# Score-maxima path reworked: one combined maxima buffer, a single reduction, an fp32 transpose, and the high/low fp16 split moved after it

A Trainium2 kernel in raw Bass, reviewed for correctness before it was run.

## The reference

~~~python
import numpy as np
import jax
import jax.numpy as jnp
def _softmax(x, axis=-1):
    return jax.nn.softmax(x, axis=axis)
def _gelu(x):
    return jax.nn.gelu(x, approximate=True)
def _silu(x):
    return jax.nn.silu(x)
def _sigmoid(x):
    return jax.nn.sigmoid(x)
def _layernorm(x, axis=-1, eps=1e-05):
    m = jnp.mean(x, axis=axis, keepdims=True)
    v = jnp.var(x, axis=axis, keepdims=True)
    return (x - m) / jnp.sqrt(v + eps)
def _scatter_add(tgt, idx, src, axis=0):
    return tgt.at[idx].add(src)
def _segment_sum(src, seg, n):
    return jax.ops.segment_sum(src, seg, n)
kernel_name = 'mk_recurrent_d1_jaxref_r4_e15d0d'
def setup_inputs(seed: int=0):
    np.random.seed(seed)
    _w = jnp.asarray
    def _L0_attn_setup():
        import jax, jax.numpy as jnp
        import numpy as np
        import math
        N_EMBD = 256
        N_HEAD = 16
        HEAD_DIM = N_EMBD // N_HEAD
        BLOCK_SIZE = 512
        ROPE_BASE = 10000.0
        B, T = (4, 512)
        def _rope_cache(n_pos):
            theta = 1.0 / ROPE_BASE ** (jnp.arange(0, HEAD_DIM, 2, dtype=jnp.float32) / HEAD_DIM)
            idx_theta = jnp.arange(n_pos, dtype=jnp.float32)[:, None] * theta[None, :]
            return (jnp.cos(idx_theta), jnp.sin(idx_theta))
        def _apply_rope(x):
            cos, sin = _rope_cache(x.shape[1])
            cos = cos[None, :, None, :]
            sin = sin[None, :, None, :]
            xs = x.reshape(*x.shape[:-1], HEAD_DIM // 2, 2)
            x0, x1 = (xs[..., 0], xs[..., 1])
            out = jnp.stack([x0 * cos - x1 * sin, x1 * cos + x0 * sin], axis=-1)
            return out.reshape(x.shape)
        key = jax.random.key(seed)
        ks = jax.random.split(key, 5)
        x = jax.random.normal(ks[0], (B, T, N_EMBD), dtype=jnp.float32)
        s1 = 1.0 / math.sqrt(N_EMBD)
        W_attn = jax.random.uniform(ks[1], (N_EMBD, 3 * N_EMBD), jnp.float32, -s1, s1)
        b_attn = jax.random.uniform(ks[2], (3 * N_EMBD,), jnp.float32, -s1, s1)
        W_proj = jax.random.uniform(ks[3], (N_EMBD, N_EMBD), jnp.float32, -s1, s1)
        b_proj = jax.random.uniform(ks[4], (N_EMBD,), jnp.float32, -s1, s1)
        return {'x': x, 'W_attn': W_attn, 'b_attn': b_attn, 'W_proj': W_proj, 'b_proj': b_proj}
    _L0_attn_in = _L0_attn_setup()
    def _L0_ffn_setup():
        import jax, jax.numpy as jnp
        import numpy as np
        DIM = 256
        HIDDEN = 768
        SCALE = 1.0 / 127.0
        def _dequant(w_int, dtype):
            return w_int.astype(dtype) * jnp.asarray(SCALE, dtype)
        key = jax.random.key(seed)
        k_x, k_g, k_u, k_d = jax.random.split(key, 4)
        x = jax.random.normal(k_x, (4, 512, DIM), dtype=jnp.float32)
        w_gate = jax.random.randint(k_g, (HIDDEN, DIM), -127, 128, dtype=jnp.int32)
        w_up = jax.random.randint(k_u, (HIDDEN, DIM), -127, 128, dtype=jnp.int32)
        w_down = jax.random.randint(k_d, (DIM, HIDDEN), -127, 128, dtype=jnp.int32)
        return {'x': x, 'w_gate': w_gate, 'w_up': w_up, 'w_down': w_down}
    _L0_ffn_in = _L0_ffn_setup()
    _d = {'L0_attn_x': _L0_attn_in['x'], 'L0_attn_W_attn': _L0_attn_in['W_attn'], 'L0_attn_b_attn': _L0_attn_in['b_attn'], 'L0_attn_W_proj': _L0_attn_in['W_proj'], 'L0_attn_b_proj': _L0_attn_in['b_proj'], 'L0_ffn_w_gate': _L0_ffn_in['w_gate'], 'L0_ffn_w_up': _L0_ffn_in['w_up'], 'L0_ffn_w_down': _L0_ffn_in['w_down']}
    _x0 = _d['L0_attn_x']
    _d['L0_attn_x'] = jax.random.normal(jax.random.fold_in(jax.random.key(seed), 1), (8, 1024, 256), dtype=_x0.dtype)
    del _x0
    return _d
def reference(L0_attn_x, L0_attn_W_attn, L0_attn_b_attn, L0_attn_W_proj, L0_attn_b_proj, L0_ffn_w_gate, L0_ffn_w_up, L0_ffn_w_down):
    def _L0_attn_ref(x, W_attn, b_attn, W_proj, b_proj):
        import jax, jax.numpy as jnp
        import numpy as np
        import math
        N_EMBD = 256
        N_HEAD = 16
        HEAD_DIM = N_EMBD // N_HEAD
        BLOCK_SIZE = 512
        ROPE_BASE = 10000.0
        B, T = (4, 512)
        def _rope_cache(n_pos):
            theta = 1.0 / ROPE_BASE ** (jnp.arange(0, HEAD_DIM, 2, dtype=jnp.float32) / HEAD_DIM)
            idx_theta = jnp.arange(n_pos, dtype=jnp.float32)[:, None] * theta[None, :]
            return (jnp.cos(idx_theta), jnp.sin(idx_theta))
        def _apply_rope(x):
            cos, sin = _rope_cache(x.shape[1])
            cos = cos[None, :, None, :]
            sin = sin[None, :, None, :]
            xs = x.reshape(*x.shape[:-1], HEAD_DIM // 2, 2)
            x0, x1 = (xs[..., 0], xs[..., 1])
            out = jnp.stack([x0 * cos - x1 * sin, x1 * cos + x0 * sin], axis=-1)
            return out.reshape(x.shape)
        Bx, Tx, C = x.shape
        qkv = jnp.einsum('btc,cd->btd', x, W_attn) + b_attn
        q, k, v = jnp.split(qkv, 3, axis=2)
        q = q.reshape(Bx, Tx, N_HEAD, HEAD_DIM).transpose(0, 2, 1, 3)
        k = k.reshape(Bx, Tx, N_HEAD, HEAD_DIM).transpose(0, 2, 1, 3)
        v = v.reshape(Bx, Tx, N_HEAD, HEAD_DIM).transpose(0, 2, 1, 3)
        q = _apply_rope(q)
        k = _apply_rope(k)
        scale = 1.0 / math.sqrt(HEAD_DIM)
        att = jnp.einsum('bhqd,bhkd->bhqk', q, k) * scale
        causal = jnp.tril(jnp.ones((Tx, Tx), dtype=bool))
        att = jnp.where(causal[None, None], att, -jnp.inf)
        att = jax.nn.softmax(att, axis=-1)
        y = jnp.einsum('bhqk,bhkd->bhqd', att, v)
        y = y.transpose(0, 2, 1, 3).reshape(Bx, Tx, C)
        return jnp.einsum('btc,cd->btd', y, W_proj) + b_proj
    def _L0_ffn_ref(x, w_gate, w_up, w_down):
        import jax, jax.numpy as jnp
        import numpy as np
        DIM = 256
        HIDDEN = 768
        SCALE = 1.0 / 127.0
        def _dequant(w_int, dtype):
            return w_int.astype(dtype) * jnp.asarray(SCALE, dtype)
        wg = _dequant(w_gate, x.dtype)
        wu = _dequant(w_up, x.dtype)
        wd = _dequant(w_down, x.dtype)
        gate = jnp.einsum('bsd,hd->bsh', x, wg)
        up = jnp.einsum('bsd,hd->bsh', x, wu)
        h = jax.nn.silu(gate) * up
        return jnp.einsum('bsh,dh->bsd', h, wd)
    x = L0_attn_x
    xn = _layernorm(x, axis=-1)
    s = _L0_attn_ref(xn, L0_attn_W_attn, L0_attn_b_attn, L0_attn_W_proj, L0_attn_b_proj)
    g = _silu(_L0_ffn_ref(xn, L0_ffn_w_gate, L0_ffn_w_up, L0_ffn_w_down))
    x = x + s * g
    return x
_drawn_inputs = setup_inputs
def setup_inputs(seed=0):
    import zlib
    import numpy as np
    out = dict(_drawn_inputs(seed))
    spreads = {}
    factors = {}
    for name, (base, spread) in spreads.items():
        noise = np.random.default_rng([zlib.crc32(name.encode()), seed]).standard_normal(out[name].shape)
        drawn = base * np.exp(spread * noise) if base else spread * noise
        out[name] = jnp.asarray(drawn.astype(out[name].dtype))
    for name, factor in factors.items():
        out[name] = (out[name] * factor).astype(out[name].dtype)
    return out
~~~

## The kernel before

This version passed the check below.

Parts that the change does not touch are left out, as marked.

~~~python
import numpy as np
import concourse.bass as bass
from concourse import mybir
from contextlib import ExitStack
B, T, C, H, D, HID = 8, 1024, 256, 16, 16, 768
P = 128
TT = T // P
GROUPS, GH = 4, 4
STEPS = 9
MIXED = 2
CH = 512
PARTS = 3
MROW = PARTS * D
LOW_ROW = (2, 1)
TROW = MROW
MAXROW = TROW + TT
FAR = 65504.0
SIDE = 64
LEAD = 12
NST, NRING, NSET = 3, 4, 3
STACK_LOADS = 4
QK_BITS = 5
QK_SCALE = 4.0 ** QK_BITS
M_UNIT = 32768.0
QSCALE = 1.0 / 127.0
OUT_BITS = 4
OUT_UNIT = 2.0 ** OUT_BITS
EPS = 1e-5
NEG = -3.0e38
BLOCKS = [[(0, 0)], [(0, 1), (0, 3)], [(0, 2), (1, 6)], [(1, 4)], [(1, 5), (1, 7)], [(1, 0)], [(1, 1)], [(1, 2)], [(1, 3)]]
ITEMS = ('BF', 'EA', 'FF', 'FF', 'AE', 'AF', 'EA', 'EF', 'BF')
# ... lines 32 to 58 left out
SEGMENTS = item_segments()
TASKS = {
# ... lines 61 to 97 left out
SLOTS = GROUPS * STEPS
PRO_LN = [("LNS", p) for p in range(4)] + [("LNR",)] + [("LNA", tt) for tt in range(TT)]
FRONT = sorted([e for e, found in SEGMENTS.items() if all(t < 4 for t, _, _, _ in found)],
               key=lambda e: any(p for _, _, _, p in SEGMENTS[e]))
BACK = [e for e in SEGMENTS if e not in FRONT]
AHEAD = [(s, h) for s in range(STEPS, LEAD) for h in range(2)]
PRO_IN = [("TX", 0, 0), ("TX", 1, 0), ("TX", 0, 1), ("TX", 1, 1)]
PRO_QD = [("QD", 0, 0, 0), ("QD", 1, 0, 0)]
BESIDE = ([("QK", 0, which, c) for which in range(2) for c in range(2)]
# ... lines 107 to 115 left out
PRO_MX = ([("QD", 0, 1, 0)] + mx(FRONT[:1]) + [("QD", 1, 1, 0)] + mx(FRONT[1:2])
          + beside(mx(FRONT[2:]), [("QD", which, p, 1) for which in range(2) for p in range(2)], 1)
          + beside(mx(BACK + AHEAD[:1]), BESIDE, 2) + [("MT", 0)] + mx(AHEAD[1:]))
PRO = PRO_LN + PRO_IN + PRO_QD + PRO_MX
SUBS = [t for t in PRO if t[0] in ("QD", "QK")]
def maxima_at(kind, slot, half):
    return [("MX", slot, half)] if has_max(kind, slot) else []
EPI = [("YT", 3, 1), ("FT", 2), ("FT", 3), ("FP", 2), ("FP", 3)]
END_FROM = 16
END_TASKS = {
# ... lines 126 to 142 left out
PAIR = ("YG", "YR", "YB", "YC", "YN")
# ... lines 144 to 148 left out
                                  or task[0] in PAIR and task[1] == 1)
def tasks_at(kind, slot):
    found = [] if kind == "last" and slot >= END_FROM else TASKS.get(slot, [])
    found = found + END_TASKS.get(slot, []) * (kind == "last")
    return [t for t in found if not (kind == "first" and of_last(t)) and not (kind == "last" and of_next(t))]
def has_max(kind, slot):
    return kind != "last" or slot + LEAD < SLOTS
LAG = {
    "scalar": {"TX": 0, "QD": 0, "QK": 0, "UPG": 0, "UPU": 0, "V": 0, "DN": 0, "FT": 0, "FP": 0, "MT": 0},
    "vector": {"TX": 0, "QK": 0, "UPG": 0, "DN": 0, "FT": 0, "YT": 0, "LNS": 0, "BP": 0, "YR": 1},
    "gpsimd": {"LNR": 2, "LNA": 0, "XC": 1, "UPU": 2, "HI": 4, "LO": 4, "FP": 2, "FP_G": 2, "FP_X": 4, "YN": 1, "YH": 1, "YL": 2},
    "sync": {"QK": 2, "MT": 0, "FP": 5, "YS": 0, "YG": 0, "YB": 0, "YC": 1},
}
PART_OF = {"HI": "UPU", "LO": "UPU", "FP_G": "FP", "FP_X": "FP", "YH": "YN", "YL": "YN"}
def parts_at(engine, kind, slot, half):
    found = []
    for name, late in sorted(LAG[engine].items(), key=lambda item: -item[1]):
        at = 2 * slot + half - late
        if at >= 0 and at % 2 == 0:
# ... lines 168 to 184 left out
ORDER = {"pro": PRO, "epi": EPI}
# ... lines 186 to 208 left out
BANK = bank_uses()
HID_SCALE = 0.25 * OUT_UNIT * QSCALE ** 3
NEWTON = 3
SCALE_STEPS = 14
RSTD_STEPS = 2 + 4 * NEWTON
LN_EACH = 2 * TT + RSTD_STEPS
USES = [Tally(lambda k, t, b=b: [(t, name) for name in names_of(k, t) if BANK[k, t, name] == b])
        for b in range(NRING)]
BY = {name: Tally(lambda k, t, name=name: [t] if t[0] in name.split("+") else [])
# ... lines 218 to 260 left out
def build_program(nc, x, w_attn, b_attn, w_proj, b_proj, w_gate_t, w_up_t, w_down_t, rope_cos, rope_sin, out):
    fp32, bf16, fp16, i32 = mybir.dt.float32, mybir.dt.bfloat16, mybir.dt.float16, mybir.dt.int32
    ALU, ACT, AX = mybir.AluOpType, mybir.ActivationFunctionType, mybir.AxisListType
    sums_dram = nc.dram_tensor("sums_scratch", (2 * GH, T), fp32).ap()
    inv_dram = nc.dram_tensor("inv_scratch", (2 * GH, T), fp32).ap()
    parts_dram = nc.dram_tensor("parts_scratch", (2, 2, P, PARTS, T), fp16).ap()
    x_tiles = x.rearrange("b (t p) c -> b p t c", p=P)
    out_tiles = out.rearrange("b (t p) c -> b p t c", p=P)
    with ExitStack() as ctx:
        def sb(name, shape, dt):
            return ctx.enter_context(nc.sbuf_tensor(name, shape, dt))
        def sem(name):
            return ctx.enter_context(nc.semaphore(name))
# ... lines 274 to 286 left out
        b_low = sb("b_low", [P, 4], fp32)
        pick = sb("pick", [P, 2, P], fp32)
        low_at = sb("low_at", [P, 2, 2 * D], fp32)
        low = sb("low", [P, 2], fp32)
        warm = sb("warm", [P, 1], fp32)
        b_qk = sb("b_qk", [P, 4], fp32)
        b_vc = sb("b_vc", [P, 2], fp32)
        b_pr = sb("b_pr", [P, C], fp32)
        ident = sb("ident", [P, P], fp32)
        ident16 = sb("ident16", [P, P], fp16)
        tri = sb("tri", [P, CH], fp32)
        parts = sb("parts", [P, 2, 2, T], fp16)
        xn = sb("xn", [P, TT, C], fp32)
        xh = sb("xh", [P, 2, T], fp16)
        xl = sb("xl", [P, 2, T], fp16)
        xh1 = sb("xh1", [P, 2, CH], fp16)
        xl1 = sb("xl1", [P, 2, CH], fp16)
        q_st = sb("q_st", [P, GROUPS, 2, T], fp16)
        k_st = sb("k_st", [P, GROUPS, 2, T], fp16)
        v_pad = sb("v_pad", [P, TT, H, D + 1], fp32)
        pexp = sb("pexp", [P, NSET * GH, CH], fp32)
        yT = sb("yT", [P, 2, CH], fp32)
        yn = sb("yn", [P, TT, C], fp32)
        yp, rb = (yn[:, 4 * k:4 * k + 4, :].rearrange("p (q t) c -> p q (t c)", q=2) for k in range(2))
        ynT = sb("ynT", [P, 2, 2, 2, CH], fp16)
        ysum = sb("ysum", [P, 4 * D], fp32)
        yinv = sb("yinv", [P, 4 * D], fp32)
        w_pr16 = sb("w_pr16", [P, 2, 2, C], fp16)
        yrec = sb("yrec", [P, 4, 4 * GH], fp32)
        mx_a = sb("mx_a", [P, 2, 2, 2, TT], fp32)
        mx_b = sb("mx_b", [P, 2, 2, 2, TT // 2], fp32)
        mx_p = sb("mx_p", [P, 2, 2, 2, TT], fp16)
        mT = sb("mT", [2 * GH * TT, P], fp16)
        hT = sb("hT", [P, 2, HID // P, CH], fp16)
        th = sb("th", [P, 2, CH], fp32)
        ga = sb("ga", [P, 2, CH], fp32)
        ups = sb("ups", [P, 2, CH], fp32)
        hf = sb("hf", [P, 2, CH], fp32)
        g2 = sb("g2", [P, TT, C], fp32)
        cosb = g2[:, 0, :].rearrange("p (a n) -> p a n", a=2)
        sinb = g2[:, 1, :].rearrange("p (a n) -> p a n", a=2)
        xo = sb("xo", [P, 2, 2, C], fp32)
# ... lines 329 to 347 left out
        st = ctx.enter_context(nc.psum_tensor("st", [P, NST, CH], fp32))
        ring = ctx.enter_context(nc.psum_tensor("ring", [P, NRING, CH], fp32))
        acc = ctx.enter_context(nc.psum_tensor("acc", [P, CH], fp32))
# ... lines 351 to 382 left out
        ring_ready = [sem(f"ring_ready{b}") for b in range(NRING)]
        ring_free = [sem(f"ring_free{b}") for b in range(NRING)]
        qk_high = sem("qk_high")
        k_const = sem("k_const")
        scale_chain = sem("scale_chain")
        wmax_turned = sem("wmax_turned")
        nb_ready = sem("nb_ready")
        parts_out = [sem("q_parts_out"), sem("k_parts_out")]
        stack_in = [sem(f"stack_in{g}") for g in range(GROUPS)]
        mp_chain = sem("mp_chain")
        mrow_in = [sem(f"mrow_in{g}") for g in range(GROUPS)]
        st_ready = sem("st_ready")
        exp_done = sem("exp_done")
        tri_done = sem("tri_done")
        tri_ready = sem("tri_ready")
        pv_done = sem("pv_done")
        acc_out = sem("acc_out")
        yrec_ready = sem("yrec_ready")
        y_moved = [sem(f"y_moved{q}") for q in range(2)]
# ... lines 402 to 421 left out
        block = ctx.enter_context(nc.Block())
        def turn(eng, we, wo, cos, sin, tmp, chain, base=0, scale=None):
            for dst, a, b in ((tmp[0], we, cos), (tmp[1], wo, sin), (tmp[2], wo, cos), (tmp[3], we, sin)):
                if scale is None:
# ... lines 426 to 428 left out
            last.then_inc(chain, 1)
            eng.wait_ge(chain, base + 1)
            eng.tensor_tensor(we, tmp[0], tmp[1], ALU.subtract)
            return eng.tensor_tensor(wo, tmp[2], tmp[3], ALU.add)
        def wide(part, which, kt, cols):
            rows = w_wide[:, part, which, kt, :, :].rearrange("p q (a n) -> p (q a) n", a=2)[:, :, 0:MROW]
            return (rows.rearrange("p q (d r) -> p q d r", r=PARTS),
                    cols.rearrange("p (q d o) -> p q d o", o=1, d=D).broadcast_to([P, 4, D, PARTS]))
        def normalise(eng, tt):
            eng.tensor_scalar(xn[:, tt, :], xn[:, tt, :], lnv[:, tt, 0:1], rstd[:, tt:tt + 1],
                              ALU.subtract, ALU.mult).then_inc(xn_ready, 1)
        def rstd_steps(eng, kind, i, pause):
            base = LN_EACH * ln_number(kind, i) + 2 * TT
            def step(ins, k):
                ins.then_inc(ln_chain, 1)
                if k < 2 + 4 * NEWTON:
                    eng.wait_ge(ln_chain, base + k)
                    if pause is not None:
                        stand(eng, pause)
            eng.wait_ge(ln_chain, base)
            if pause is not None:
                stand(eng, pause)
# ... lines 451 to 465 left out
        def wait_done(eng, kind, i, task, name=""):
            eng.wait_ge(ring_free[bank(kind, task, name)], use(kind, i, task, name))
        def load_stack(eng, pause, i, g, which, stores):
            stack = (q_st, k_st)[which]
            eng.wait_ge(parts_out[which], 32 * stores)
            stand(eng, pause)
            wait(eng, st_ready, STEPS * GH * (4 * i + g - GROUPS + 1))
            rows = parts_dram[g // 2, which, 64 * (g % 2):64 * (g % 2) + 64, :, :]
            sides = rows.rearrange("(p a d) r n -> a (d r) p n", a=2, d=D)
            for a in range(2):
                eng.dma_start(stack[SIDE * a:SIDE * a + MROW, g, :, :], sides[a]).then_inc(stack_in[g], 16)
        def rows_of_maxima(eng, g, sides):
            for a in sides:
                for part in range(2):
                    row = SIDE * a + MAXROW + part
                    first = 2 * TT * (2 * a + part)
                    eng.dma_start(q_st[row:row + 1, g, :, :].rearrange("o p (t n) -> o (p t) n", t=TT),
                                  mT[first:first + 2 * TT, :]).then_inc(mrow_in[g], 16)
        def run(engine, body, prologue, epilogue):
            prologue()
            body("first", 0)
            for i in range(1, B - 1):
                body("mid", i)
            body("last", B - 1)
            epilogue()
        w_raw = {
            "gate": hT[:, 0, :, :].rearrange("p m n -> p (m n)").bitcast(i32).rearrange("p (k n) -> p k n", k=2),
# ... lines 493 to 497 left out
        def _(sp):
            def store_parts(kind, i, hf_, which):
                for c in range(2):
                    if kind == "pro":
                        sp.wait_ge(sub_done, SUBS.index(("QK", hf_, which, c)) + 1)
                    else:
                        wait_done(sp, kind, i, ("QK", hf_, which, c))
                    stand(sp, sp_stand)
                low_at_row = LOW_ROW[which]
# ... lines 507 to 519 left out
            def store_maxima(kind, i, g):
                wait_done(sp, kind, i, ("MT", g))
                rows_of_maxima(sp, g, range(2))
            def lasting_rows(g0, g1, done):
# ... lines 524 to 652 left out
        def _(pe):
# ... lines 654 to 722 left out
            def task(kind, i, t):
# ... lines 724 to 764 left out
                if t[0] in ("UPG", "UPU"):
# ... lines 766 to 771 left out
                    products(dst, [(w[:, kt, m * P:(m + 1) * P], xpart[:, kt, 0:CH])
                                   for kt in range(2) for xpart in (high, low)]).then_inc(ready, 1)
                if t[0] == "DN":
                    c, tt = t[1:3]
                    if tt == 0:
                        pe.wait_ge(h_low, BY["UPU"].at(kind, i, ("UPU", c, HID // P - 1)))
                    dst, ready = take(kind, i, t)
                    products(dst[:, 0:C], [(hT[:, low, m, tt * P:(tt + 1) * P], w_dn[:, m, :])
                                           for m in range(HID // P) for low in range(2)]).then_inc(ready, 1)
                if t[0] == "YT":
                    _, yg, qc = t
                    pe.wait_ge(acc_out, 2 * (4 * (B - 1) + yg) + qc + 1)
                    dst, ready = take(kind, i, t)
                    for tt in range(4):
                        mm = nc.tensor.transpose(dst[:, tt * P:(tt + 1) * P], yT[:, qc, tt * P:(tt + 1) * P],
                                                 ident[:, :])
                    mm.then_inc(ready, 1)
                if t[0] == "FT":
                    tp = t[1]
                    if t == ("FT", 0, "end"):
                        wait_done(pe, kind, i, ("YT", 3, 0))
                    if tp == 2:
                        wait_done(pe, kind, i, ("YT", 3, 1))
                    dst, ready = take(kind, i, t)
                    for kt in range(2):
                        for t2 in range(2):
                            mm = nc.tensor.transpose(dst[:, kt * 2 * P + t2 * P:kt * 2 * P + (t2 + 1) * P],
                                                     yn[:, 2 * tp + t2, kt * P:(kt + 1) * P], ident[:, :])
                    mm.then_inc(ready, 1)
                if t[0] == "FP":
                    tp = t[1]
                    if turned(kind, t):
                        wait_done(pe, kind, i, ("FT",) + t[1:])
                    else:
                        pe.wait_ge(y_low, pair_number(i, 1, tp // 2))
                    dst, ready = take(kind, i, t)
                    for t2 in range(2):
                        first = 2 * P * (tp % 2) + t2 * P
                        toks = slice(first, first + P)
                        mm = products(dst[:, t2 * C:(t2 + 1) * C],
                                      [pair for kt in range(2)
                                       for pair in ((ynT[:, tp // 2, 0, kt, toks], w_pr16[:, 0, kt, :]),
                                                    (ynT[:, tp // 2, 0, kt, toks], w_pr16[:, 1, kt, :]),
                                                    (ynT[:, tp // 2, 1, kt, toks], w_pr16[:, 0, kt, :]))])
                    mm.then_inc(ready, 1)
                if t[0] == "MT":
                    pe.wait_ge(mp_chain, 3 * BY["MT"].at(kind, i, t))
                    dst, ready = take(kind, i, t)
                    nc.tensor.transpose(dst[0:2 * GH * TT, :].bitcast(fp16)[:, 0:P],
                                        mx_p[:, :, :, :, :].rearrange("p a s j t -> p (a s j t)"), ident16[:, :])\
                        .then_inc(ready, 1)
                if t[0] == "BP":
                    pe.wait_ge(bv_ready, 1)
                    pe.wait_ge(w_in["proj"], 16)
                    dst, ready = take(kind, i, t)
                    for kt in range(2):
                        mm = nc.tensor.matmul(dst[:, 0:C], bv_wide[:, kt, :], w_pr[:, kt, :], start=kt == 0, stop=kt == 1)
                    mm.then_inc(ready, 1)
            def prologue():
                pe.wait_ge(const_ready, 1)
                pe.wait_ge(scale_chain, 3)
                nc.tensor.transpose(st[0:4, 0, 0:P], w_top[:, :], ident[:, :]).then_inc(wmax_turned, 1)
                pe.wait_ge(scale_chain, 6)
                pe.wait_ge(ones_ready, 1)
                nc.tensor.matmul(st[:, 1, 0:4], ones4[:, :], diag4[:, :], start=True, stop=True)\
                    .then_inc(wmax_turned, 1)
                pe.wait_ge(b_turned, 1)
                nc.tensor.transpose(st[:, 2, 0:4], b_four[:, :], ident[0:4, 0:4]).then_inc(b_spread, 1)
                pe.wait_ge(pick_ready, 2)
                pe.wait_ge(b_dir_chain, 1)
# ... lines 842 to 888 left out
        def _(act):
# ... lines 890 to 906 left out
            def task(kind, i, t):
# ... lines 908 to 910 left out
                if t[0] == "TX":
                    _, kt, c = t
                    if kind != "pro" and c == 1:
                        act.wait_ge(xc_done, 2 * (i + 1))
                    nc.scalar.activation(xh[:, kt, c * CH:(c + 1) * CH], src, ACT.Copy).then_inc(xh_ready, 1)
                if t[0] == "QD":
                    _, which, p, c = t
# ... lines 918 to 921 left out
                    nc.scalar.activation(full_of[k % 2], src, ACT.Identity,
                                         bias=b_dir[:, 2 * p + which:2 * p + which + 1]).then_inc(ring_free[b], 1)
                if t[0] == "QK":
                    _, hf_, which, c = t
# ... lines 926 to 930 left out
                    if kind == "pro":
                        k = SUBS.index(t)
                        wait(act, sub_done, k - 1)
                        nc.scalar.activation(full_of[k % 2], src, ACT.Identity, bias=bias).then_inc(ring_free[b], 1)
                if t[0] == "V":
                    _, hf_, tq = t
                    nc.scalar.activation(v_pad[:, 4 * tq:4 * tq + 4, 8 * hf_:8 * hf_ + 8, 0:D],
                                         src.rearrange("p (t h d) -> p t h d", t=4, d=D), ACT.Copy)\
                        .then_inc(ring_free[b], 1)
                if t[0] == "UPG":
                    wait_th(kind, i, t)
                    nc.scalar.activation(th[:, th_buffer(kind, t), :], src, ACT.Tanh, scale=0.5 * QSCALE)\
                        .then_inc(th_ready, 1)
                if t[0] == "UPU":
                    wait(act, h_full, BY["UPU"].at(kind, i, t) - 2)
                    nc.scalar.activation(ups[:, t[2] % 2, :], src, ACT.Copy, scale=HID_SCALE).then_inc(ring_free[b], 1)
                if t[0] == "DN":
                    wait_th(kind, i, t)
                    nc.scalar.activation(th[:, th_buffer(kind, t), 0:C], src[:, 0:C], ACT.Tanh, scale=1.0 / OUT_UNIT)\
                        .then_inc(th_ready, 1)
                if t[0] == "FT":
                    toks = slice(2 * P * (t[1] % 2), 2 * P * (t[1] % 2) + 2 * P)
                    nc.scalar.activation(ynT[:, t[1] // 2, 0, :, toks], src.rearrange("p (k n) -> p k n", k=2),
                                         ACT.Copy).then_inc(yt_high, 1)
                if t[0] == "FP":
                    act.wait_ge(o_ready, BY["FP"].at(kind, i, t))
                    nc.scalar.activation(so[:, t[1] % 2, :], src, ACT.Identity, scale=unit[:, 4:5])\
                        .then_inc(ring_free[b], 1)
                if t[0] == "MT":
                    if kind != "pro":
                        act.wait_ge(mrow_in[(t[1] - 1) % GROUPS], 16 * GH * (i + 1))
                    nc.scalar.activation(mT[:, :], src[0:2 * GH * TT, :].bitcast(fp16)[:, 0:P], ACT.Copy)\
                        .then_inc(ring_free[b], 1)
            def prologue():
                act.dma_start(b_two[:, :], b_attn[:, 0:2 * C].rearrange("o (a n) -> (o a) n", a=2))\
                    .then_inc(w_in["bias_two"], 16)
                act.wait_ge(warm_ready, 1)
                nc.scalar.activation(warm[:, :], warm[:, :], ACT.Exp)
                for h in range(2):
                    act.wait_ge(x_first[h], 16)
                act.wait_ge(nb_ready, 1)
                for tt in range(TT):
                    nc.scalar.activation(xn[:, tt, :], xn[:, tt, :], ACT.Identity, scale=rstd[:, tt:tt + 1],
                                         bias=nb[:, tt:tt + 1]).then_inc(xn_ready, 1)
                for which in range(2):
                    cols = slice(which * C, which * C + C)
                    act.wait_ge(w_chain, 2 * which + 2)
                    nc.scalar.activation(w16[:, 0, :, cols], w_qkv[:, :, cols], ACT.Copy).then_inc(w_high, 1)
                    for kt in range(2):
                        dst, four = wide(0, which, kt, w_qkv[:, kt, which * C:which * C + SIDE])
                        nc.scalar.activation(dst, four, ACT.Copy).then_inc(wide_high, 1)
                    for kt in range(2):
                        task("pro", 0, ("TX", kt, which))
                act.wait_ge(scale_chain, SCALE_STEPS)
                nc.scalar.activation(w16[:, 0, :, 2 * C:3 * C], w_qkv[:, :, 2 * C:3 * C], ACT.Identity,
                                     scale=unit[:, 2:3]).then_inc(w_high, 1)
                for t in parts_of("scalar", PRO_QD + PRO_MX):
                    if t == ("QD",) + PRO_QD[0][1:]:
# ... lines 989 to 993 left out
                nc.scalar.activation(w_pr16[:, 0, :, :], w_pr[:, :, :], ACT.Identity, scale=unit[:, 3:4])\
                    .then_inc(pr_high, 1)
                wait_done(act, "pro", 0, ("MT", 0))
                stand(act, act_stand)
                rows_of_maxima(act, 0, (1,))
# ... lines 999 to 1016 left out
        @block.vector
        def _(dve):
            def max_take(kind, i, slot, half):
                _, g, s = max_of(kind, i, slot)
                t_ring = ("MX", slot, half)
                par = g % 2
                found = SEGMENTS[s, half]
                if (kind, t_ring) == ("pro", ("MX",) + FRONT[0]):
                    dve.wait_ge(tri_ready, 1)
                for a in range(2):
                    b = bank(kind, t_ring, a)
                    wait_ready(dve, kind, i, t_ring, a)
                    at = 0
                    for t, k0, w, p in found:
                        dst = mx_b[:, par, a, p, t - 4:t - 3] if k0 else mx_a[:, par, a, p, t:t + 1]
                        src = ring[:, b, at:at + w]
                        if k0 + w == (t + 1) * P:
                            top_ = nc.vector.tensor_tensor_reduce(
                                out=src, in0=src, in1=tri[:, CH - w:CH], scale=1.0, scalar=NEG,
                                op0=ALU.add, op1=ALU.max, accum_out=dst)
                        else:
                            top_ = nc.vector.reduce_max(dst, src, AX.X)
                        at += w
                    top_.then_inc(ring_free[b], 1)
            def split_maxima(kind, i, t):
                par = t[1] % 2
                base = 3 * (BY["MT"].at(kind, i, t) - 1)
                m = mx_a[:, par, :, :, :]
                wait_done(dve, *last_max(kind, i, t), 1)
                nc.vector.tensor_tensor(m[:, :, :, 4:8], m[:, :, :, 4:8], mx_b[:, par, :, :, :], ALU.max)\
                    .then_inc(mp_chain, 1)
                dve.wait_ge(mp_chain, base + 1)
                if kind != "pro":
                    wait_ready(dve, *mt_before(kind, i, t))
                nc.vector.tensor_scalar(mx_p[:, :, 0, :, :], m, -1.0 / M_UNIT, None, ALU.mult).then_inc(mp_chain, 1)
                dve.wait_ge(mp_chain, base + 2)
                nc.vector.scalar_tensor_tensor(out=mx_p[:, :, 1, :, :], in0=m, scalar=-1.0 / M_UNIT,
                                               in1=mx_p[:, :, 0, :, :], op0=ALU.mult,
                                               op1=ALU.subtract).then_inc(mp_chain, 1)
            def stats(kind, i, p):
                if p == 0 and kind != "pro":
                    dve.wait_ge(x_in, 16 * ln_number(kind, i))
                if p % 2 == 0 and kind == "pro":
                    dve.wait_ge(x_first[p // 2], 16)
                for tt in (2 * p, 2 * p + 1):
                    nc.vector.bn_stats(ln6[:, tt, :], xn[:, tt, :]).then_inc(ln_chain, 1)
                dve.wait_ge(ln_chain, LN_EACH * ln_number(kind, i) + 4 * p + 2)
                stand(dve, dve_stand)
                for tt in (2 * p, 2 * p + 1):
                    nc.vector.bn_aggr(lnv[:, tt, :], ln6[:, tt, :]).then_inc(ln_chain, 1)
            def task(kind, i, t):
# ... lines 1068 to 1075 left out
                if t[0] == "TX":
                    _, kt, c = t
                    cols = slice(c * CH, (c + 1) * CH)
                    dve.wait_ge(xh_ready, BY["TX"].at(kind, i, t))
                    nc.vector.tensor_tensor(xl[:, kt, cols], src, xh[:, kt, cols], ALU.subtract)\
                        .then_inc(ring_free[b], 1)
                if t[0] == "QK":
                    _, hf_, which, c = t
                    dve.wait_ge(qk_high, BY["QK"].at(kind, i, t))
                    part = parts[:, which, :, c * CH:(c + 1) * CH]
                    nc.vector.scalar_tensor_tensor(out=part[:, 1, :], in0=src,
                                                   scalar=b_qk[:, 2 * which + hf_:2 * which + hf_ + 1],
                                                   in1=part[:, 0, :], op0=ALU.add, op1=ALU.subtract)\
                        .then_inc(ring_free[b], 1)
                if t[0] == "UPG":
                    dve.wait_ge(th_ready, BY["UPG+DN"].at(kind, i, t))
                    wait(dve, h_full, BY["UPG"].at(kind, i, t) - 2)
                    nc.vector.scalar_tensor_tensor(out=ga[:, t[2] % 2, :], in0=th[:, th_buffer(kind, t), :], scalar=1.0,
                                                   in1=src, op0=ALU.add, op1=ALU.mult).then_inc(ring_free[b], 1)
                if t[0] == "DN":
                    c, tt = t[1:3]
                    dve.wait_ge(th_ready, BY["UPG+DN"].at(kind, i, t))
                    if kind != "first" and tt == 0:
                        dve.wait_ge(so_scaled, BY["FP"].at(kind, i, ("FP", 2 * c + 1)))
                    nc.vector.scalar_tensor_tensor(out=g2[:, 4 * c + tt, :], in0=th[:, th_buffer(kind, t), 0:C],
                                                   scalar=1.0, in1=src[:, 0:C], op0=ALU.add, op1=ALU.mult)\
                        .then_inc(ring_free[b], 1)
                if t[0] == "FT":
                    dve.wait_ge(yt_high, BY["FT"].at(kind, i, t))
                    toks = slice(2 * P * (t[1] % 2), 2 * P * (t[1] % 2) + 2 * P)
                    nc.vector.tensor_tensor(ynT[:, t[1] // 2, 1, :, toks], src.rearrange("p (k n) -> p k n", k=2),
                                            ynT[:, t[1] // 2, 0, :, toks], ALU.subtract).then_inc(ring_free[b], 1)
                if t[0] == "YT":
                    _, yg, qc = t
                    wait_ready(dve, kind, i, t)
                    rec = yrec[:, (BY["YT"].at(kind, i, t) - 1) % 4, :]
                    y4 = src.rearrange("p (t j r) -> p t j r", t=4, r=32)
                    nc.vector.reciprocal(rec.rearrange("p (t j o) -> p t j o", t=4, o=1),
                                         y4[:, :, :, D:D + 1]).then_inc(yrec_ready, 1)
                    dve.wait_ge(yrec_ready, BY["YT"].at(kind, i, t))
                    if t == ("YT", 0, 0):
                        dve.wait_ge(y_low, 4 * (B - 1))
                    nc.vector.tensor_tensor(
                        yn[:, 4 * qc:4 * qc + 4, yg * 64:yg * 64 + 64].rearrange("p t (j d) -> p t j d", d=D),
                        y4[:, :, :, 0:D],
                        rec.rearrange("p (t j o) -> p t j o", t=4, o=1).broadcast_to([P, 4, GH, D]),
                        ALU.mult).then_inc(ring_free[b], 1)
                if t[0] == "BP":
                    dve.wait_ge(w_in["rest"], 16)
                    wait_ready(dve, kind, i, t)
                    nc.vector.tensor_tensor(b_pr[:, :], b_pr[:, :], src[:, 0:C], ALU.add).then_inc(bp_chain, 1)
                    dve.wait_ge(bp_chain, 1)
                    nc.vector.tensor_scalar(b_pr[:, :], b_pr[:, :], 1.0 / OUT_UNIT, None, ALU.mult)\
                        .then_inc(ring_free[b], 1)
            def weight_maxima():
                dve.wait_ge(w_in["attn"], 16)
                nc.vector.tensor_reduce(w_top[:, 0:3], w_qkv.rearrange("p k (a n) -> p a k n", a=3), AX.XY,
                                        ALU.max, apply_absolute_value=True).then_inc(scale_chain, 1)
            def scale_step(ins, count):
                ins.then_inc(scale_chain, 1)
                dve.wait_ge(scale_chain, count)
            def spread_maxima():
                dve.wait_ge(wmax_turned, 1)
                scale_step(nc.vector.tensor_reduce(top4[:, :], st[0:4, 0, 0:P], AX.X, ALU.max), 4)
                scale_step(nc.vector.scalar_tensor_tensor(out=top4[0:2, :], in0=b_top[:, :], scalar=1.0 / np.sqrt(C),
                                                          in1=top4[0:2, :], op0=ALU.mult, op1=ALU.max), 5)
                dve.wait_ge(const_ready, 1)
                scale_step(nc.vector.tensor_scalar(diag4[:, :], ident[0:4, 0:4], top4[:, :], None, ALU.mult), 6)
            def scales():
# ... lines 1145 to 1290 left out
        def _(pool):
# ... lines 1292 to 1298 left out
            def task(kind, i, t):
# ... lines 1300 to 1347 left out
                if t[0] in ("FP", "FP_G", "FP_X"):
# ... lines 1349 to 1357 left out
                    if t[0] == "FP_G":
                        if tp == 3:
                            wait_done(pool, kind, i, ("DN", 1, 3))
                        pool.wait_ge(so_biased, k)
                        nc.gpsimd.tensor_tensor(s, s, g2[:, 2 * tp:2 * tp + 2, :].rearrange("p t c -> p (t c)"),
# ... lines 1363 to 1366 left out
                        o = xo[:, tp % 2, :, :].rearrange("p t c -> p (t c)")
                        nc.gpsimd.tensor_tensor(o, o, s, ALU.add).then_inc(o_ready, 1)
            def prologue():
                pool.memset(warm[:, :], 0.0).then_inc(warm_ready, 1)
                pool.memset(ident[:, :], 0.0).then_inc(const0, 1)
                pool.memset(ones4[:, :], 1.0).then_inc(ones_ready, 1)
                pool.wait_ge(const0, 1)
                pool.affine_select(out=ident[:, :], in_=ident[:, :], compare_op=ALU.not_equal, fill=1.0, base=0,
                                   pattern=[[-1, P]], channel_multiplier=1).then_inc(const_ready, 1)
                pool.memset(low_at[:, :, :], 0.0).then_inc(const0, 1)
                pool.memset(pick[:, :, :], 0.0).then_inc(const0, 1)
                pool.memset(ident16[:, :], 0.0).then_inc(const0, 1)
                pool.memset(tri[:, :], 0.0).then_inc(const0, 1)
                pool.memset(w_wide[:, :, :, :, :, :].rearrange("p s w k q (a n) -> p (s w k q a) n", a=2)[:, :, MROW:SIDE], 0.0)
                pool.memset(hf[0:64, 0, :], 0.0).then_inc(k_const, 1)
                pool.memset(hf[0:64, 1, :], float(np.uint32(0x78007800).view(np.float32))).then_inc(k_const, 1)
                pool.wait_ge(const0, 5)
                for p in range(2):
                    m = pick[:, p, :].rearrange("p (a n) -> p a n", a=2)[:, :, 0:MROW].rearrange("p a (d r) -> p a d r", r=PARTS)
                    pool.affine_select(out=m, in_=m, compare_op=ALU.not_equal, fill=1.0, base=-2 * D * p,
                                       pattern=[[-D, 2], [-1, D], [0, PARTS]], channel_multiplier=1).then_inc(pick_ready, 1)
                for which in range(2):
                    m = low_at[:, which, :].rearrange("p (a d) -> p a d", d=D)
                    pool.affine_select(out=m, in_=m, compare_op=ALU.not_equal, fill=1.0, base=-LOW_ROW[which],
                                       pattern=[[-SIDE, 2], [-PARTS, D]], channel_multiplier=1).then_inc(pick_ready, 1)
                pool.affine_select(out=ident16[:, :], in_=ident16[:, :], compare_op=ALU.not_equal, fill=1.0, base=0,
                                   pattern=[[-1, P]], channel_multiplier=1).then_inc(const_ready, 1)
                pool.wait_ge(k_const, 2)
                pool.affine_select(out=k_rows[0:64, :], in_=k_rows[0:64, :], compare_op=ALU.is_ge, fill=0.0, base=-MAXROW,
                                   pattern=[[0, T]], channel_multiplier=1).then_inc(k_const, 1)
                for source, half, far in ((q_rows, 0, -FAR), (k_rows, 1, FAR)):
                    m = source[0:64, :].rearrange("r (t h n) -> r t h n", t=TT, h=2)[:, :, half, :]
                    if half == 1:
                        pool.wait_ge(k_const, 4)
                    pool.affine_select(out=m, in_=m, compare_op=ALU.not_equal, fill=far, base=-TROW,
                                       pattern=[[-1, TT], [0, 64]], channel_multiplier=1).then_inc(k_const, 1)
                pool.wait_ge(w_in["bias"], 16)
                pool.wait_ge(w_in["rope_four"], 32)
# ... lines 1405 to 1407 left out
                pool.affine_select(out=tri[:, CH - P:CH], in_=tri[:, CH - P:CH], compare_op=ALU.is_ge, fill=NEG,
                                   base=0, pattern=[[-1, P]], channel_multiplier=1).then_inc(tri_ready, 1)
                pool.memset(v_pad[:, :, 0:8, D:D + 1], 1.0).then_inc(ones_ready, 1)
                pool.memset(v_pad[:, :, 8:16, D:D + 1], 1.0).then_inc(ones_ready, 1)
# ... lines 1412 to 1417 left out
                def sub(t):
                    k = SUBS.index(t)
                    wait_done(pool, "pro", 0, t)
                    if t[0] == "QD":
                        _, which, p, c = t
                        nc.gpsimd.tensor_tensor((q_st, k_st)[which][:, 0, p, c * CH:(c + 1) * CH], full_of[k % 2],
                                                high_of[k % 2], ALU.subtract).then_inc(sub_done, 1)
                    else:
                        _, hf_, which, c = t
# ... lines 1427 to 1454 left out
_OUT = ((B, T, C), "float32")
def kernel(**inputs):
# ... lines 1457 to 1461 left out
    tables = {n: np.ascontiguousarray(np.broadcast_to(np.tile(f(angle).astype(np.float32).reshape(1, -1), (1, 2)),
# ... lines 1463 to 1477 left out
    for name, a in arrays.items():
        a = np.ascontiguousarray(a)
        maps[f"in_{name}"] = a
        args.append(nc.dram_tensor(f"in_{name}", a.shape, _mybir.dt.from_np(a.dtype), kind="ExternalInput").ap())
    shape, dtype = _OUT
    out = nc.dram_tensor("out_0", shape, _mybir.dt.from_np(np.dtype(dtype)), kind="ExternalOutput").ap()
# ... lines 1484 to 1487 left out
~~~

## The change

The row maxima of the scores were merged and split into fp16 high and low halves by three chained vector instructions, then turned with an fp16 identity. The new version writes both key segments of each query tile into one buffer pre-filled with `NEG`, reduces them with one vector instruction, and turns the fp32 result with the existing `ident`. The split follows the transpose: ScalarE writes the scaled high half and VectorE the remainder straight from PSUM. This drops `ident16` and two links of the vector chain, and the transposed tile has 32 rows instead of 64.

~~~diff
--- before.py
+++ after.py
@@ -154,9 +154,9 @@
 def has_max(kind, slot):
     return kind != "last" or slot + LEAD < SLOTS
 LAG = {
     "scalar": {"TX": 0, "QD": 0, "QK": 0, "UPG": 0, "UPU": 0, "V": 0, "DN": 0, "FT": 0, "FP": 0, "MT": 0},
-    "vector": {"TX": 0, "QK": 0, "UPG": 0, "DN": 0, "FT": 0, "YT": 0, "LNS": 0, "BP": 0, "YR": 1},
+    "vector": {"TX": 0, "QK": 0, "UPG": 0, "DN": 0, "FT": 0, "YT": 0, "LNS": 0, "BP": 0, "YR": 1, "MT": 0},
     "gpsimd": {"LNR": 2, "LNA": 0, "XC": 1, "UPU": 2, "HI": 4, "LO": 4, "FP": 2, "FP_G": 2, "FP_X": 4, "YN": 1, "YH": 1, "YL": 2},
     "sync": {"QK": 2, "MT": 0, "FP": 5, "YS": 0, "YG": 0, "YB": 0, "YC": 1},
 }
 PART_OF = {"HI": "UPU", "LO": "UPU", "FP_G": "FP", "FP_X": "FP", "YH": "YN", "YL": "YN"}
@@ -292,9 +292,8 @@
         b_qk = sb("b_qk", [P, 4], fp32)
         b_vc = sb("b_vc", [P, 2], fp32)
         b_pr = sb("b_pr", [P, C], fp32)
         ident = sb("ident", [P, P], fp32)
-        ident16 = sb("ident16", [P, P], fp16)
         tri = sb("tri", [P, CH], fp32)
         parts = sb("parts", [P, 2, 2, T], fp16)
         xn = sb("xn", [P, TT, C], fp32)
         xh = sb("xh", [P, 2, T], fp16)
@@ -312,12 +311,11 @@
         ysum = sb("ysum", [P, 4 * D], fp32)
         yinv = sb("yinv", [P, 4 * D], fp32)
         w_pr16 = sb("w_pr16", [P, 2, 2, C], fp16)
         yrec = sb("yrec", [P, 4, 4 * GH], fp32)
-        mx_a = sb("mx_a", [P, 2, 2, 2, TT], fp32)
-        mx_b = sb("mx_b", [P, 2, 2, 2, TT // 2], fp32)
-        mx_p = sb("mx_p", [P, 2, 2, 2, TT], fp16)
-        mT = sb("mT", [2 * GH * TT, P], fp16)
+        mx_s = sb("mx_s", [P, 2, GH, TT, 2], fp32)
+        mx_m = sb("mx_m", [P, GH * TT], fp32)
+        mT = sb("mT", [GH * TT, 2, P], fp16)
         hT = sb("hT", [P, 2, HID // P, CH], fp16)
         th = sb("th", [P, 2, CH], fp32)
         ga = sb("ga", [P, 2, CH], fp32)
         ups = sb("ups", [P, 2, CH], fp32)
@@ -388,9 +386,11 @@
         wmax_turned = sem("wmax_turned")
         nb_ready = sem("nb_ready")
         parts_out = [sem("q_parts_out"), sem("k_parts_out")]
         stack_in = [sem(f"stack_in{g}") for g in range(GROUPS)]
-        mp_chain = sem("mp_chain")
+        mx_clear = sem("mx_clear")
+        mx_ready = sem("mx_ready")
+        mt_high = sem("mt_high")
         mrow_in = [sem(f"mrow_in{g}") for g in range(GROUPS)]
         st_ready = sem("st_ready")
         exp_done = sem("exp_done")
         tri_done = sem("tri_done")
@@ -477,11 +477,11 @@
         def rows_of_maxima(eng, g, sides):
             for a in sides:
                 for part in range(2):
                     row = SIDE * a + MAXROW + part
-                    first = 2 * TT * (2 * a + part)
+                    first = 2 * TT * a
                     eng.dma_start(q_st[row:row + 1, g, :, :].rearrange("o p (t n) -> o (p t) n", t=TT),
-                                  mT[first:first + 2 * TT, :]).then_inc(mrow_in[g], 16)
+                                  mT[first:first + 2 * TT, part, :]).then_inc(mrow_in[g], 16)
         def run(engine, body, prologue, epilogue):
             prologue()
             body("first", 0)
             for i in range(1, B - 1):
@@ -814,13 +814,11 @@
                                                     (ynT[:, tp // 2, 0, kt, toks], w_pr16[:, 1, kt, :]),
                                                     (ynT[:, tp // 2, 1, kt, toks], w_pr16[:, 0, kt, :]))])
                     mm.then_inc(ready, 1)
                 if t[0] == "MT":
-                    pe.wait_ge(mp_chain, 3 * BY["MT"].at(kind, i, t))
+                    pe.wait_ge(mx_ready, BY["MT"].at(kind, i, t))
                     dst, ready = take(kind, i, t)
-                    nc.tensor.transpose(dst[0:2 * GH * TT, :].bitcast(fp16)[:, 0:P],
-                                        mx_p[:, :, :, :, :].rearrange("p a s j t -> p (a s j t)"), ident16[:, :])\
-                        .then_inc(ready, 1)
+                    nc.tensor.transpose(dst[0:GH * TT, 0:P], mx_m[:, :], ident[:, :]).then_inc(ready, 1)
                 if t[0] == "BP":
                     pe.wait_ge(bv_ready, 1)
                     pe.wait_ge(w_in["proj"], 16)
                     dst, ready = take(kind, i, t)
@@ -958,10 +956,10 @@
                         .then_inc(ring_free[b], 1)
                 if t[0] == "MT":
                     if kind != "pro":
                         act.wait_ge(mrow_in[(t[1] - 1) % GROUPS], 16 * GH * (i + 1))
-                    nc.scalar.activation(mT[:, :], src[0:2 * GH * TT, :].bitcast(fp16)[:, 0:P], ACT.Copy)\
-                        .then_inc(ring_free[b], 1)
+                    nc.scalar.activation(mT[:, 0, :], src[0:GH * TT, 0:P], ACT.Copy, scale=-1.0 / M_UNIT)\
+                        .then_inc(mt_high, 1)
             def prologue():
                 act.dma_start(b_two[:, :], b_attn[:, 0:2 * C].rearrange("o (a n) -> (o a) n", a=2))\
                     .then_inc(w_in["bias_two"], 16)
                 act.wait_ge(warm_ready, 1)
@@ -1022,14 +1020,15 @@
                 par = g % 2
                 found = SEGMENTS[s, half]
                 if (kind, t_ring) == ("pro", ("MX",) + FRONT[0]):
                     dve.wait_ge(tri_ready, 1)
+                    dve.wait_ge(mx_clear, 1)
                 for a in range(2):
                     b = bank(kind, t_ring, a)
                     wait_ready(dve, kind, i, t_ring, a)
                     at = 0
                     for t, k0, w, p in found:
-                        dst = mx_b[:, par, a, p, t - 4:t - 3] if k0 else mx_a[:, par, a, p, t:t + 1]
+                        dst = mx_s[:, par, 2 * a + p, t, (k0 > 0):(k0 > 0) + 1]
                         src = ring[:, b, at:at + w]
                         if k0 + w == (t + 1) * P:
                             top_ = nc.vector.tensor_tensor_reduce(
                                 out=src, in0=src, in1=tri[:, CH - w:CH], scale=1.0, scalar=NEG,
@@ -1039,21 +1038,14 @@
                         at += w
                     top_.then_inc(ring_free[b], 1)
             def split_maxima(kind, i, t):
                 par = t[1] % 2
-                base = 3 * (BY["MT"].at(kind, i, t) - 1)
-                m = mx_a[:, par, :, :, :]
                 wait_done(dve, *last_max(kind, i, t), 1)
-                nc.vector.tensor_tensor(m[:, :, :, 4:8], m[:, :, :, 4:8], mx_b[:, par, :, :, :], ALU.max)\
-                    .then_inc(mp_chain, 1)
-                dve.wait_ge(mp_chain, base + 1)
                 if kind != "pro":
                     wait_ready(dve, *mt_before(kind, i, t))
-                nc.vector.tensor_scalar(mx_p[:, :, 0, :, :], m, -1.0 / M_UNIT, None, ALU.mult).then_inc(mp_chain, 1)
-                dve.wait_ge(mp_chain, base + 2)
-                nc.vector.scalar_tensor_tensor(out=mx_p[:, :, 1, :, :], in0=m, scalar=-1.0 / M_UNIT,
-                                               in1=mx_p[:, :, 0, :, :], op0=ALU.mult,
-                                               op1=ALU.subtract).then_inc(mp_chain, 1)
+                nc.vector.tensor_reduce(mx_m[:, :].rearrange("p (r o) -> p r o", o=1),
+                                        mx_s[:, par, :, :, :].rearrange("p r t s -> p (r t) s"), AX.X, ALU.max)\
+                    .then_inc(mx_ready, 1)
             def stats(kind, i, p):
                 if p == 0 and kind != "pro":
                     dve.wait_ge(x_in, 16 * ln_number(kind, i))
                 if p % 2 == 0 and kind == "pro":
@@ -1098,8 +1090,13 @@
                     if kind != "first" and tt == 0:
                         dve.wait_ge(so_scaled, BY["FP"].at(kind, i, ("FP", 2 * c + 1)))
                     nc.vector.scalar_tensor_tensor(out=g2[:, 4 * c + tt, :], in0=th[:, th_buffer(kind, t), 0:C],
                                                    scalar=1.0, in1=src[:, 0:C], op0=ALU.add, op1=ALU.mult)\
+                        .then_inc(ring_free[b], 1)
+                if t[0] == "MT":
+                    dve.wait_ge(mt_high, BY["MT"].at(kind, i, t))
+                    nc.vector.scalar_tensor_tensor(out=mT[:, 1, :], in0=src[0:GH * TT, 0:P], scalar=-1.0 / M_UNIT,
+                                                   in1=mT[:, 0, :], op0=ALU.mult, op1=ALU.subtract)\
                         .then_inc(ring_free[b], 1)
                 if t[0] == "FT":
                     dve.wait_ge(yt_high, BY["FT"].at(kind, i, t))
                     toks = slice(2 * P * (t[1] % 2), 2 * P * (t[1] % 2) + 2 * P)
@@ -1372,26 +1369,24 @@
                 pool.memset(ones4[:, :], 1.0).then_inc(ones_ready, 1)
                 pool.wait_ge(const0, 1)
                 pool.affine_select(out=ident[:, :], in_=ident[:, :], compare_op=ALU.not_equal, fill=1.0, base=0,
                                    pattern=[[-1, P]], channel_multiplier=1).then_inc(const_ready, 1)
+                pool.memset(mx_s[:, :, :, :, :], NEG).then_inc(mx_clear, 1)
                 pool.memset(low_at[:, :, :], 0.0).then_inc(const0, 1)
                 pool.memset(pick[:, :, :], 0.0).then_inc(const0, 1)
-                pool.memset(ident16[:, :], 0.0).then_inc(const0, 1)
                 pool.memset(tri[:, :], 0.0).then_inc(const0, 1)
                 pool.memset(w_wide[:, :, :, :, :, :].rearrange("p s w k q (a n) -> p (s w k q a) n", a=2)[:, :, MROW:SIDE], 0.0)
                 pool.memset(hf[0:64, 0, :], 0.0).then_inc(k_const, 1)
                 pool.memset(hf[0:64, 1, :], float(np.uint32(0x78007800).view(np.float32))).then_inc(k_const, 1)
-                pool.wait_ge(const0, 5)
+                pool.wait_ge(const0, 4)
                 for p in range(2):
                     m = pick[:, p, :].rearrange("p (a n) -> p a n", a=2)[:, :, 0:MROW].rearrange("p a (d r) -> p a d r", r=PARTS)
                     pool.affine_select(out=m, in_=m, compare_op=ALU.not_equal, fill=1.0, base=-2 * D * p,
                                        pattern=[[-D, 2], [-1, D], [0, PARTS]], channel_multiplier=1).then_inc(pick_ready, 1)
                 for which in range(2):
                     m = low_at[:, which, :].rearrange("p (a d) -> p a d", d=D)
                     pool.affine_select(out=m, in_=m, compare_op=ALU.not_equal, fill=1.0, base=-LOW_ROW[which],
                                        pattern=[[-SIDE, 2], [-PARTS, D]], channel_multiplier=1).then_inc(pick_ready, 1)
-                pool.affine_select(out=ident16[:, :], in_=ident16[:, :], compare_op=ALU.not_equal, fill=1.0, base=0,
-                                   pattern=[[-1, P]], channel_multiplier=1).then_inc(const_ready, 1)
                 pool.wait_ge(k_const, 2)
                 pool.affine_select(out=k_rows[0:64, :], in_=k_rows[0:64, :], compare_op=ALU.is_ge, fill=0.0, base=-MAXROW,
                                    pattern=[[0, T]], channel_multiplier=1).then_inc(k_const, 1)
                 for source, half, far in ((q_rows, 0, -FAR), (k_rows, 1, FAR)):
~~~

## The check

The check is the build for the chip, then a run in the instruction-level simulator with its race detector on. The run must end, and the outputs must be finite and agree with the reference within bounds. The ways it can end:

A. it passes
B. a data race: two accesses to the same memory (SBUF, PSUM or DRAM) that nothing orders, a PSUM bank conflict among them
C. a semaphore race: a wait that different increments can meet, or an increment or clear that is not ordered with a wait and can change what the wait sees
D. deadlock or hang: instructions wait on each other for ever, whether the build finds the cycle, the simulator stops, or the run times out
E. NaN or inf turns up in an output or on the way
F. wrong values: finite, but they differ from the reference by more than the check allows
G. a read of memory that was never written or still holds another tile's data, or an access out of bounds
H. the build refuses the kernel: no space, an operand or instruction that the hardware rules do not allow, or a check of the builder such as low-precision accumulation
I. the chip stops the program with an error

## The review, before the run

**`mx_s` initialisation.** Tiles with `t < 4` never write column 1. `pool.memset(mx_s[...], NEG).then_inc(mx_clear, 1)` fills it, and VectorE waits `mx_clear >= 1` before its first `MX`, the `FRONT[0]` event. This orders memset against later writes and covers every read. For `t >= 4` both columns are rewritten for each group. Column 0 replaces `mx_a`, which was already read in full, so `NEG` never survives the reduction.

**`mx_s` reuse.** Parity `g % 2` is kept. Maxima run 12 slots ahead and a group lasts 9. Group g's maxima end near slot 9g-4, and those of g+2 start near 9g+6. Writer and reader are both VectorE. The reduction waits on `last_max(..., 1)`, the wait that already protected the first old instruction.

**`mx_m`.** It has a single buffer, as `mx_p` had. The overwrite follows `wait_ready(dve, *mt_before(...))`, so the earlier transpose has read it. PE waits `mx_ready >= BY["MT"].at(...)`. The old code used `3 * at` and `3 * (at - 1)`, so `at` starts at 1 and one increment per MT is right.

**PSUM bank of MT.** PE writes `dst[0:32, 0:128]`. ScalarE reads it and increments `mt_high`, and VectorE waits on that before reading. Only VectorE now increments `ring_free[b]`, once per use as before. The two readers cannot collide.

**`mT`.** The SP and ScalarE DMAs wait for `ring_free`. That follows VectorE's write of part 1, which follows ScalarE's write of part 0. For reuse, ScalarE waits `mrow_in[(g-1) % 4] >= 64 * (i+1)`, which is four DMAs of 16. VectorE inherits this order through `mt_high`.

**Indices.** The row is `(2a+p)*8 + t`. `first = 2 * TT * a` takes 16 rows in (p, t) order, matching `o (p t) n`. Shapes are 16×128 on both sides.

**Constants.** `const0` now gets ident, low_at, pick and tri, so `wait_ge(const0, 4)` fits. `const_ready` now stops at 1. Every shown wait asks for 1. A wait for 2 in an omitted line would hang.

**Numerics.** High is fp16 of `-m/32768`. Low is the same product minus high. The offset is common to numerator and denominator, so small errors cancel. `ACT.Copy` with `scale` is already used by `UPU`.

**Build rules.** The vector split has one PSUM operand, all starting at partition 0. The fp32 transpose of [128, 32] resembles the `w_top` one. The memset has four free dimensions, within the 4-D operand layout that the Trainium skill's SBUF page describes. Keeping a trailing 1 in the `tensor_reduce` output resembles `top4`. SBUF grows by 128 bytes per partition (1024 to 1152).

**Least trusted: VectorE order.** VectorE now has an `MT` task, added only through `LAG["vector"]`. ScalarE's prologue waits for it with `wait_done(act, "pro", 0, ("MT", 0))`. If VectorE's omitted prologue did not run that task, or ran it before `split_maxima`, everything would hang.

Two things argue against that. `BP` looks like prologue-only work, yet it is listed in `LAG["vector"]`, so that prologue appears to be driven by the table. `PRO_MX` also puts `AHEAD[:1]` between the last group-0 maxima and `MT`, which suggests that the split is tied to the maxima and not to the MT entry.

In the body, lag 0 matches `UPG` and `DN`, which already make VectorE wait on ScalarE in the same way. ScalarE's own MT wait concerns DMAs a whole group old. No cycle shows in the visible code.

Chances: A 64%, B 5%, C 3%, D 15%, E 1%, F 3%, G 2%, H 6%, I 1%.

Forecast: A.

## The result

The version passed the check. It also gave the right result on a Trainium2 chip.

## Why

The pass says that nothing failed in this run. The printed lines account for most of that.

**Initial fill of `mx_s`.** The reduction reads both columns of all eight query tiles. Column 1 of tiles 0 to 3 is never a maximum's target: the old code indexed `mx_b` with `t - 4`, so only tiles 4 to 7 had a second segment. `pool.memset(mx_s[:, :, :, :, :], NEG).then_inc(mx_clear, 1)` fills it. `dve.wait_ge(mx_clear, 1)` stands in `max_take` for `FRONT[0]`, the first `MX` event in `PRO_MX`, so it precedes every VectorE write and read of the buffer. Without the memset the reduction would read column 1 of tiles 0 to 3, memory that was never written. Without the wait no semaphore of the memset itself would stand between the fill and the first maxima; the `tri_ready` wait beside it comes from a later GpSimd instruction. Column 0 is real for every tile, so `NEG` never leaves the reduction.

**The bank of `MT`.** ScalarE and VectorE now both read it. ScalarE signals `mt_high`, VectorE waits `mt_high >= BY["MT"].at(...)`, and only VectorE increments `ring_free[b]`. `FT` uses the same arrangement with `yt_high`. Had the activation kept its `ring_free` increment, each use would have counted twice, and PE or the row DMAs could have gone ahead before the low half existed.

**`mT`.** A wait on `ring_free` for `MT` now means that both halves are written: VectorE increments it after waiting for ScalarE. Before the next overwrite ScalarE waits `mrow_in[(t[1] - 1) % GROUPS]` for `16 * GH * (i + 1)`. Called with `range(2)`, `rows_of_maxima` issues two sides times two parts, four DMAs of 16, so such a call adds 64, which is `16 * GH`. VectorE's write of part 1 has no such wait of its own and inherits the order through `mt_high`.

**`mx_m`.** There is one buffer. `wait_ready(dve, *mt_before(kind, i, t))` is kept before its overwrite, as it stood before the first write of `mx_p`. PE's wait went from three increments per `MT` on `mp_chain` to one on `mx_ready`, matching the single reduction.

**Counts that shrank.** `const0` has four increments left (`ident`, `low_at`, `pick`, `tri`) and the wait says 4. At 5 GpSimd would have stopped there for ever. `const_ready` lost its second increment. The run ended, so no wait that it reached needed that one.

**Row order.** The reduction's output row is `(2a + p) * 8 + t`. Side a therefore occupies rows 16a to 16a+15, and `first = 2 * TT * a` takes those. The old factor `2a + part` would have asked for rows up to 63 of a 32-row tile.

**Numerics.** High is fp16 of `-m/32768`, and low is the same fp32 product minus high. The split is the old one, moved behind an fp32 transpose. The outputs agreed in the simulator and were right on the chip.

**VectorE's place for `MT`.** ScalarE's prologue has `wait_done(act, "pro", 0, ("MT", 0))`, and that increment now comes from VectorE. VectorE's prologue is left out. Since the run ended, VectorE must execute that `MT`, and after the reduction, because PE waits on `mx_ready` before the transpose; its place in the prologue is not shown.

The evidence does not settle where the reduction sits among VectorE's other work, how much slack the new ScalarE-to-VectorE step has, or whether the kernel is faster. None of the slips named above was run.

## On a chip

The PSUM page of the Trainium skill says that the chip does not arbitrate two engines on one bank and quadrant, so the `mt_high` wait between the two reads of the `MT` bank matters there as well. The version gave the right result on a Trainium2 chip; its timing is not shown.

## The review in hindsight

The forecast was right. The deciding steps were the ones that counted: "The old code used `3 * at` and `3 * (at - 1)`, so `at` starts at 1 and one increment per MT is right", the four `const0` increments, and the single `ring_free` increment, now made by the last reader of the bank. The review also saw that VectorE's write of part 1 of `mT` inherits its order after the earlier row DMAs through `mt_high`.

The least trusted place was well chosen. ScalarE's prologue waits for an increment that had moved to VectorE, and the VectorE prologue that has to make it is left out. The review argued from `BP` being listed in `LAG["vector"]` and from the order inside `PRO_MX`. Those are inferences, and the run that ended confirms the result they pointed to, not each step. The concern about a wait for `const_ready` at 2 in an omitted line was fair and is closed by the same run.

## What to carry to other kernels

When a PSUM bank gains a reader on a second engine, in the same quadrant, chain the two engines' reads with a semaphore and let only the last one release the bank. Then check every wait on that release for what it now promises, here both halves of `mT`. When a change deletes an instruction that increments a shared semaphore, recount every wait on that semaphore. When a merged buffer has places that no producer writes, look for the fill, the value that is neutral for the reduction, and the wait that puts the fill before the first use.
